# A change to a kernel

A Trainium2 kernel in raw Bass. Each change is traced through the code before it is run; then its result is given, and at the end why.

## The inputs

From the reference program:

~~~python
kernel_name = 'mk_adaln_ffn_d1_seqx_r4_560e10'
~~~

The reference program's inputs, by name, type and shape:

~~~text
x: float32 [16, 256, 256]
condB_zX: float32 [16]
condB_zY: float32 [16]
condB_zR: float32 [16]
L0_ffn_ln1_w: float32 [256]
L0_ffn_ln1_b: float32 [256]
L0_ffn_in_proj_w: float32 [768, 256]
L0_ffn_in_proj_b: float32 [768]
L0_ffn_out_proj_w: float32 [256, 256]
L0_ffn_out_proj_b: float32 [256]
L0_ffn_ln2_w: float32 [256]
L0_ffn_ln2_b: float32 [256]
L0_ffn_router_w: float32 [8, 256]
L0_ffn_w1: float32 [8, 256, 512]
L0_ffn_w2: float32 [8, 512, 256]
~~~

## The kernel

This version passes the check below. Parts that the changes do not touch are left out, as marked.

~~~python
from contextlib import ExitStack
import concourse.bass as bass
from concourse import mybir
P = 128
F32 = mybir.dt.float32
F32R = mybir.dt.float32r
BF16 = mybir.dt.bfloat16
I32 = mybir.dt.int32
U32 = mybir.dt.uint32
ALU = mybir.AluOpType
ACT = mybir.ActivationFunctionType
AX = mybir.AxisListType.X
EPS = 1e-5
def adaln_moe_block(nc, x, zX, zY, zR, ln1_w, ln1_b, in_w, in_b, out_w, out_b, ln2_w, ln2_b,
                    router_w, w1, w2, out):
    S, B, H = x.shape
    NH, D = 16, H // 16
# ... lines 18 to 24 stand in the diff
    NPV = 3
    ctx = ExitStack()
    with ctx:
        def sb(name, shape, dt=F32):
            return ctx.enter_context(nc.sbuf_tensor(name, shape, dt))
        def psum(name):
            return ctx.enter_context(nc.psum_tensor(name, [P, 512], F32))
        def sem(name):
            return ctx.enter_context(nc.semaphore(name))
        def pair(name):
# ... lines 35 to 48 stand in the diff
        wqkv = sb("wqkv", [P, HC, 3 * H])
# ... lines 50 to 64 left out
        qk_prod = sb("qk_prod", [P, 2, TP * H])
# ... lines 66 to 68 left out
        x1 = sb("x1", [P, 2, H])
# ... lines 70 to 83 stand in the diff
        xT_hi = sb("xT_hi", [P, HC, P], F32R)
# ... lines 85 to 87 left out
        y = sb("y", [P, 2, H])
# ... lines 89 to 103 stand in the diff
        w1raw = kv[:, 8:16, :]
# ... lines 105 to 107 left out
        gbuf = kv[:, 0:2 * NC, :].rearrange("p (i k) h -> p i k h", k=2)
# ... lines 109 to 135 stand in the diff
        @block.sync
        def _(sp):
            def col(a):
# ... lines 139 to 165 left out
            def stage_w1(e):
                if e >= 2:
                    sp.wait_ge(s["w1_lo_ready"], e - 1)
                sp.dma_start(w1raw[:, 4 * (e % 2):4 * (e % 2) + 4, :].rearrange("p (k u) h -> p k (u h)", k=HC),
                             w1[e].rearrange("(k p) f -> p k f", p=P)).then_inc(w1_staged[e % 2], 16)
            stage_w1(0)
# ... lines 172 to 195 stand in the diff
                if 2 <= g + 3 < E:
                    stage_w1(g + 3)
# ... lines 198 to 206 stand in the diff
                                 w2[e].rearrange("(k p) h -> p k h", p=P)).then_inc(s["w2_in"], 16)
# ... lines 208 to 243 stand in the diff
                if g >= NC:
                    sp.wait_ge(s["out_ready"], g - NC + 1)
                sp.dma_start(x1buf[:, i, :], x1_d[:, g, :]).then_inc(base_in[i], 16)
                sp.dma_start(xbuf[:, i, :], x[p, c * P:(c + 1) * P, :]).then_inc(base_in[i], 16)
            def combine_out(g):
                c, p = half_of(g)
# ... lines 250 to 269 stand in the diff
            for i in range(NC):
# ... lines 271 to 281 stand in the diff
                               pattern=[[-1, P]], channel_multiplier=1).then_inc(s["const_ready"], 1)
            pool.wait_ge(s["z_in"], 16 * 3)
            link(pool.tensor_tensor(alpha[:, 0, :], z[:, 0, :], z[:, 1, :], ALU.add))
            link(pool.tensor_scalar(alpha[:, 0, :], alpha[:, 0, :], -2.0, None, ALU.mult))
            link(pool.tensor_tensor(alpha[:, 0, :], alpha[:, 0, :], z[:, 2, :], ALU.add))
            pool.tensor_scalar(alpha[:, 1, :], z[:, 2, :], -1.0, None, ALU.mult).then_inc(s["alpha_ready"], 1)
            def later_constants():
                link(pool.memset(ones_b[:, :], 1.0))
# ... lines 290 to 297 stand in the diff
                    pool.wait_ge(s["bias_lo_in"], 16)
                pool.wait_ge(s["w1_hi_ready"], e + 1)
                part = slice(e * HC * F, (e + 1) * HC * F)
                pool.tensor_tensor(w1_lo[:, part], w1raw[:, 4 * (e % 2):4 * (e % 2) + 4, :].rearrange("p a h -> p (a h)"),
                                   w1_hi[:, part].bitcast(F32), ALU.subtract).then_inc(s["w1_lo_ready"], 1)
# ... lines 303 to 308 left out
            def diffuse(g):
# ... lines 310 to 314 left out
                pool.tensor_tensor(d, d, xud[:, i, 1, :], ALU.add).then_inc(s["du_ready"], 1)
            def deviation(g, k):
                pool.wait_ge(s[("stats1", "stats2")[k]], g + 1)
# ... lines 318 to 385 stand in the diff
            def flat(t):
# ... lines 387 to 421 left out
            def turned_in(j):
                act.wait_ge(s["x_tr"], j + 1)
                affine(xT, b_x, 1).then_inc(s["xT_sb"], 1)
                act.wait_ge(s["xT_sb"], j + 1)
                act.activation(flat(xT_hi), xT[:, :], ACT.Copy).then_inc(s["xT_hi_sb"], 1)
# ... lines 427 to 432 left out
            def store(j, i):
                act.wait_ge(s["y_sb"], j + 1)
                act.dma_start(ys_d[bass.ds(j * P, P), :], y[:, i, :]).then_inc(y_out[i], 16)
            def result(j):
                act.wait_ge(s["y_ready"], j + 1)
# ... lines 438 to 464 stand in the diff
                act.activation(q[:, g % 2, :], b_qk[:, 0:H], ACT.Copy).then_inc(s["qkv_sb"], 1)
                if p == 8:
                    act.wait_ge(s["w1_lo_ready"], E)
                if p == 0 and g > 0:
                    act.wait_ge(s["sc_ready"], g)
                act.activation(kv[:, p, :], b_qk[:, H:2 * H], ACT.Copy).then_inc(s["qkv_sb"], 1)
# ... lines 471 to 476 stand in the diff
                    if g - 1 >= 1:
                        act.wait_ge(s["o_ready"], g - 1)
                    act.activation(flat(aT), b_at[:, 0:H], ACT.Copy).then_inc(s["aT_sb"], 1)
                if g - 2 >= 0:
# ... lines 481 to 483 left out
                    affine(flat(h2T), b_tr, 1).then_inc(s["h2T_sb"], 1)
                if g == -3:
                    scale(0)
                    setup()
# ... lines 488 to 494 stand in the diff
                    act.activation(pr[:, 0:n], sc[:, 0:n], ACT.Exp, scale=SCALE).then_inc(s["exp_ready"], 1)
                if 0 < g + 3 < G:
                    scale(g + 3)
                if 0 <= g + 1 < G and not early:
# ... lines 499 to 505 stand in the diff
                        act.wait_ge(s["params_in"], 16 * 4)
                    if g + 2 >= 1:
                        act.wait_ge(s["qkv_ready"], g + 2)
# ... lines 509 to 538 stand in the diff
            def tick(ins):
                count[0] += 1
                ins.then_inc(s["dve_chain"], 1)
                return count[0]
            def need(n):
                dve.wait_ge(s["dve_chain"], n)
            def link(ins):
                need(tick(ins))
            def spread(col, n, m):
                return col.rearrange("p (n o) -> p n o", o=1).to_broadcast([P, n, m])
# ... lines 549 to 559 left out
            def low(j):
                dve.wait_ge(s["xT_hi_sb"], j + 1)
                dve.tensor_tensor(xT_lo[:, :, :].rearrange("p k b -> p (k b)"), xT[:, :],
                                  xT_hi[:, :, :].rearrange("p k b -> p (k b)").bitcast(F32), ALU.subtract).then_inc(s["xT_lo_sb"], 1)
            def result(j):
# ... lines 565 to 631 stand in the diff
                    d = du[:, (g + 2) % DU, :]
                    dve.wait_ge(s["du_ready"], g + 3)
                    st = tick(dve.bn_stats(small[:, 48:54], d))
# ... lines 635 to 640 left out
                if 0 <= g < G:
# ... lines 642 to 645 left out
                    made, summed = [], []
# ... lines 647 to 670 left out
                if 0 <= g < G:
                    need(summed[-1])
                    most = tick(dve.tensor_reduce(small[:, 0:NH], scv, AX, ALU.max))
# ... lines 674 to 689 left out
                if 0 <= g < G:
# ... lines 691 to 695 left out
                    def value_products(m):
                        t0, t1 = m * TP, min(T, m * TP + TP)
                        at = PIECES[g] + m
                        if at >= NPV:
                            dve.wait_ge(s["pv_used"], at - NPV + 1)
                        ins = dve.tensor_tensor(pv_prod[:, at % NPV, 0:(t1 - t0) * H].rearrange("p (t n d) -> p t n d", n=NH, d=D),
# ... lines 702 to 715 left out
                    last = value_products(0)
                    for m in range(1, NPIECE[g]):
                        if T - m * TP == 1 and last is not None:
                            add_pairs(m - 1, last)
                            last = None
                        this = value_products(m)
                        if last is not None:
                            add_pairs(m - 1, last)
                        last = this
                    if last is not None:
# ... lines 726 to 757 stand in the diff
            pe.wait_ge(s["const_ready"], 1)
            pe.wait_ge(s["win_in"], 16 * 3)
            for k in range(HC):
                for bank, t0 in (((b_x, b_h), (b_t, b_y))[k][0], 0), (((b_x, b_h), (b_t, b_y))[k][1], 4):
                    for t in range(4):
                        mm = pe.transpose(bank[:, t * P:(t + 1) * P], wraw[:, t0 + t, k * P:(k + 1) * P], ident[:, :])
                    mm.then_inc(s["wT_ready"], 1)
            for k in range(HC):
# ... lines 766 to 772 stand in the diff
                    mm = pe.transpose(b_x[:, k * P:(k + 1) * P], xin[:, i, k * P:(k + 1) * P], ident[:, :])
                mm.then_inc(s["x_tr"], 1)
            def expert(j):
                return pe.value_load(tab[0:1, bass.ds(j, 1)], min_val=0, max_val=E - 1)
# ... lines 777 to 789 left out
            def down(j, e):
# ... lines 791 to 793 left out
                for k in range(FC):
# ... lines 795 to 819 stand in the diff
                if g + 4 < G:
                    pe.wait_ge(s["hT_sb"], g + 5)
# ... lines 822 to 830 stand in the diff
                    if g - 2 >= 1:
                        pe.wait_ge(s["lg_sb"], g - 2)
# ... lines 833 to 843 left out
                if 0 <= g + 1 < G:
# ... lines 845 to 852 left out
                    for bank, a, b in ((b_qk, 0, 2 * H), (b_v, 2 * H, 3 * H)):
                        pe.matmul(bank[:, 0:b - a], ones_r[:, :], bias[:, a:b], start=True, stop=False)
# ... lines 855 to 862 stand in the diff
# ... lines 863 to 868 left out
                if 0 <= g < G:
# ... lines 870 to 872 left out
                    for m in range(NPIECE[g]):
                        at = PIECES[g] + m
                        n = rows_left(g, min(TP, T - m * TP))
                        pe.wait_ge(s["pv_piece"], at + 1)
                        for t in range(n):
                            for k in range(HC):
                                lo = t * H + k * P
                                mm = pe.matmul(b_at[:, k * P:(k + 1) * P], pv_prod[:, at % NPV, lo:lo + P], ident[:, :],
                                               start=(m == 0 and t == 0 and k == 0), stop=(m == NPIECE[g] - 1 and t == n - 1),
                                               skip_group_check=True)
# ... lines 883 to 916 stand in the diff
# ... lines 917 to 930 left out
~~~

## The check

Each version is built for the chip and then run in the instruction-level simulator with its race detector on. The run must end, and the outputs must be finite and agree with the reference within bounds. A version can fail by a data race, a semaphore race, a deadlock, NaN or inf, wrong values, a read of memory that it has not written, or a refusal by the build. The simulator fills memory that was never written with NaN and refuses most reads of bytes that still belong to an earlier tile.

## Change 1, to the kernel above

~~~diff
--- before.py
+++ after.py
@@ -18,7 +18,13 @@
     E, _, F = w1.shape
     HC, FC = H // P, F // P
     G = B // P * S
-    TILES = 2 * S + E - 1
+    ENDS = (12, 24, G)
+    GROUPS = [range(a, b) for a, b in zip((0,) + ENDS, ENDS)]
+    NG = len(GROUPS)
+    GMAX = max(len(r) for r in GROUPS)
+    NTILES = [2 * len(r) + E - 1 for r in GROUPS]
+    FIRST = [sum(NTILES[:r]) for r in range(NG + 1)]
+    ALL = FIRST[NG]
     SCALE = float(D) ** -0.5
     DU = 5
     TP = 4
@@ -35,14 +41,14 @@
             return [sem(f"{name}{i}") for i in range(2)]
         hn2_d = nc.dram_tensor("hn2_d", [P, G, H], F32).ap()
         x1_d = nc.dram_tensor("x1_d", [P, G, H], F32).ap()
-        xs_d = nc.dram_tensor("xs_d", [2 * TILES * P, H], F32).ap()
-        ys_d = nc.dram_tensor("ys_d", [2 * TILES * P, H], F32).ap()
+        xs_d = nc.dram_tensor("xs_d", [ALL * P, H], F32).ap()
+        ys_d = nc.dram_tensor("ys_d", [ALL * P, H], F32).ap()
         ident = sb("ident", [P, P])
         ones_r = sb("ones_r", [2, P], F32R)
         lower = sb("lower", [P, P], BF16)
         ones_b = sb("ones_b", [P, P], BF16)
-        iota_i = sb("iota_i", [P, TILES], I32)
-        iota_t = sb("iota_t", [P, TILES])
+        iota_i = sb("iota_i", [P, max(NTILES)], I32)
+        iota_t = sb("iota_t", [P, max(NTILES)])
         ln = sb("ln", [P, 4, HC])
         z = sb("z", [P, 3, S])
         alpha = sb("alpha", [P, 2, S])
@@ -70,14 +76,16 @@
         small = sb("small", [P, 64])
         mv = sb("mv", [P, 2, 2])
         rstd = sb("rstd", [P, 3])
-        logits = sb("logits", [P, S, E])
+        logits = sb("logits", [P, G, E])
+        gates = sb("gates", [P, G, 2])
         top8 = sb("top8", [P, G, 8])
-        idx8 = sb("idx8", [P, S, 8], U32)
-        idxf = sb("idxf", [P, S, 2])
+        idx8 = sb("idx8", [P, G, 8], U32)
+        idxf = sb("idxf", [P, 2, GMAX])
         smalli = sb("smalli", [P, 8], I32)
-        chosen = sb("chosen", [P, S * E], BF16)
-        slot = sb("slot", [P, 2, G], U32)
-        tab = sb("tab", [P, 2 * TILES], I32)
+        chosen = sb("chosen", [P, GMAX * E], BF16)
+        slot_row = sb("slot_row", [P, 2, G], U32)
+        tab = sb("tab", [P, ALL], I32)
+        zeros = sb("zeros", [P, H])
         rows = sb("rows", [P, 2, H])
         xin = sb("xin", [P, 2, H])
         xT = sb("xT", [P, HC * P])
@@ -89,15 +97,16 @@
         b_tr, b_qk, b_v, b_at, b_x, b_h, b_t, b_y = [psum(n) for n in
             ("b_tr", "b_qk", "b_v", "b_at", "b_x", "b_h", "b_t", "b_y")]
         names = """const_ready params_in z_in win_in bias_in wT_ready wT_sb wr_sb bias_split bias_lo_in alpha_ready
-            w1_hi_ready w1_lo_ready w2_in zero_ready zero_done
+            w1_hi_ready w1_lo_ready w2_in zero_ready
             sums_ready scaled du_ready stats1 stats2 rstd1 rstd2 xhat1 xhat2 hT_ready hT_sb h2T_ready h2T_sb
             qkv_ready qkv_sb sc_ready exp_ready pv_piece pv_used aT_sb o_ready x1_ready lg_ready lg_sb
-            rt_sub rt_exp rt_m rt_cum slots_ready
+            rt_sub rt_exp rt_m rt_cum rt_cum_sb slots_ready
             x_tr xT_sb xT_hi_sb xT_lo_sb h_ready gelu_done hT2_ready hmT_sb y_ready y_sb
             out_ready dve_chain pool_chain""".split()
         s = {n: sem(n) for n in names}
         w1_staged, x_in, x1_stored, hn2_stored, rows_in, scattered, xin_in, y_out = [pair(n) for n in
             ("w1_staged", "x_in", "x1_stored", "hn2_stored", "rows_in", "scattered", "xin_in", "y_out")]
+        zero_done = [sem(f"zero_done{i}") for i in range(NG)]
         NC = 4
         gathered, base_in, stored = [[sem(f"{n}{i}") for i in range(NC)] for n in ("gathered", "base_in", "stored")]
         wraw = kv[:, 0:8, :]
@@ -109,27 +118,37 @@
         x1buf = kv[:, 8:8 + NC, :]
         xbuf = kv[:, 12:12 + NC, :]
         obuf = kv[:, 16:16 + NC, :]
-        rt = qk_prod[:, 0, 0:4 * S * E].rearrange("p (a n) -> p a n", a=4)
         NPIECE = [(g % S) // TP + 1 for g in range(G)]
         PIECES = [sum(NPIECE[:g]) for g in range(G + 1)]
-        ROUTE0 = S + 1
-        SCATTER = {ROUTE0 + 1: range(0, 6), ROUTE0 + 2: range(6, 12), ROUTE0 + 3: range(12, S)}
-        PLACES = {2: (0, 2), 3: (0, 1, 3)}
+        NPLACES = 2 + S // TP
+        ROUTE = {GROUPS[r][-1] + 2: r for r in range(NG - 1)}
+        SCATTER = {}
+        for g, r in ROUTE.items():
+            for i, step in enumerate(GROUPS[r]):
+                SCATTER[g + 1 + i // NPLACES, i % NPLACES] = step
+        PLACES = {0: (), 1: (0,), 2: (0, 2), 3: (0, 1, 3), 4: (0, 1, 3, 4)}
+        COUNTS = dict(zip(range(S, G + 2), [2, 2, 2, 2, 2, 2, 3, 3, 3, 3, 3, 2, 4, 4, 4, 4, 1, 1]))
         SLOTS = {}
         at = -1
-        for g, k in zip(range(ROUTE0 + 4, G), [2, 2, 2, 3, 3, 3, 3, 3, 3, 3]):
+        for g, k in COUNTS.items():
             for place in PLACES[k]:
                 SLOTS[g, place] = at
                 at += 1
-        LEFT = range(at, TILES)
-        NPLACES = 2 + S // TP
+        LEFT = range(at, ALL)
+        TAIL = LEFT[2]
+        COMBINE = FIRST[NG - 1] + 2
+        def group_of(j):
+            return [r for r in range(NG) if j >= FIRST[r]][-1]
         QKV_EARLY = 6
-        ZT = 6
-        ZEROS = [(t, min(ZT, 2 * TILES - t)) for t in range(0, 2 * TILES, ZT)]
+        ZT = 5
+        ZEROS = [(t, min(ZT, FIRST[r + 1] - t), r) for r in range(NG) for t in range(FIRST[r], FIRST[r + 1], ZT)]
         ZERO_FROM = 2
-        W2_FROM = 8
+        W2_FROM = 6
         def rows_left(g, n):
             return n - n // 2 if g >= S else n
+        LOOPS = (ALL - 2 - (TAIL + 2)) // 2
+        def rt(i, n, k=1):
+            return qk_prod[:, 0, i * GMAX * E:(i * GMAX + k * n) * E]
         def half_of(g):
             return g // S, g % S
         block = ctx.enter_context(nc.Block())
@@ -172,24 +191,34 @@
             stage_w1(1)
             sp.wait_ge(s["bias_split"], 2)
             sp.dma_start(bias[1:2, :].bitcast(F32), blo.bitcast(F32)).then_inc(s["bias_lo_in"], 16)
-            def tile_in(j, i, waits=True):
-                if waits:
+            def tile_in(j):
+                if j in FIRST:
+                    for i in range(2):
+                        sp.wait_ge(scattered[i], 32 * len([g for g in range(ENDS[group_of(j)]) if g % 2 == i]))
+                if j >= 2:
                     sp.wait_ge(s["x_tr"], j - 1)
-                sp.dma_start(xin[:, i, :], xs_d[bass.ds(j * P, P), :]).then_inc(xin_in[i], 16)
+                sp.dma_start(xin[:, j % 2, :], xs_d[j * P:(j + 1) * P, :]).then_inc(xin_in[j % 2], 16)
             def rows_back(g):
                 i = g % 2
+                sp.wait_ge(hn2_stored[i], 16 * (g // 2 + 1))
                 if g >= 2:
                     sp.wait_ge(scattered[i], 32 * (g // 2))
                 sp.dma_start(rows[:, i, :], hn2_d[:, g, :]).then_inc(rows_in[i], 16)
-            def slot_at(g, place):
-                t = SLOTS.get((g, place))
-                if t == -1:
-                    for i in range(2):
-                        sp.wait_ge(scattered[i], 16 * S)
-                    tile_in(0, 0, False)
-                    tile_in(1, 1, False)
-                if t is not None and t + 3 < TILES:
-                    tile_in(t + 3, (t + 3) % 2)
+            def slot(j):
+                if j == -1:
+                    tile_in(0)
+                    tile_in(1)
+                if j + 3 < ALL:
+                    tile_in(j + 3)
+            def place(g, n):
+                if (g, n) in SLOTS:
+                    slot(SLOTS[g, n])
+                if (g, n) in SCATTER:
+                    step = SCATTER[g, n]
+                    if step == 0:
+                        rows_back(0)
+                        rows_back(1)
+                    rows_back(step + 2)
             for g in range(-3, G + 2):
                 if 2 <= g + 4 < G:
                     load(g + 4)
@@ -198,9 +227,9 @@
                 if 0 <= g - ZERO_FROM < len(ZEROS):
                     if g == ZERO_FROM:
                         sp.wait_ge(s["zero_ready"], 1)
-                    t, n = ZEROS[g - ZERO_FROM]
+                    t, n, r = ZEROS[g - ZERO_FROM]
                     sp.dma_start(xs_d[t * P:(t + n) * P, :].rearrange("(t p) h -> p t h", p=P),
-                                 rows[:, 0:1, :].to_broadcast([P, n, H])).then_inc(s["zero_done"], 16)
+                                 zeros[:, :].rearrange("p (o h) -> p o h", o=1).to_broadcast([P, n, H])).then_inc(zero_done[r], 16)
                 if 0 <= g - W2_FROM < E:
                     e = g - W2_FROM
                     sp.dma_start(w2_s[:, e * FC * H:(e + 1) * FC * H].rearrange("p (k h) -> p k h", k=FC),
@@ -208,36 +237,19 @@
                 if g - 2 >= 0:
                     sp.wait_ge(s["xhat2"], g - 1)
                     sp.dma_start(hn2_d[:, g - 2, :], hn[:, 1, g % 2, :]).then_inc(hn2_stored[g % 2], 16)
-                slot_at(g, 0)
+                place(g, 0)
                 if 0 <= g - 1 < G:
                     sp.wait_ge(s["x1_ready"], g)
                     sp.dma_start(x1_d[:, g - 1, :], x1[:, (g - 1) % 2, :]).then_inc(x1_stored[(g - 1) % 2], 16)
-                for r in SCATTER.get(g, ()):
-                    if r == 0:
-                        sp.wait_ge(s["zero_done"], 16 * len(ZEROS))
-                        for i in range(2):
-                            sp.wait_ge(hn2_stored[i], 16 * (S // 2))
-                    rows_back(r)
-                for place in range(1, NPLACES):
-                    slot_at(g, place)
-            for i in range(2):
-                sp.wait_ge(hn2_stored[i], 16 * S)
-            later = [t + 3 for t in LEFT if t + 3 < TILES]
-            for j in later[:3]:
-                tile_in(j, j % 2)
-            for r in range(S):
-                rows_back(S + r)
-                if r % 2 == 1 and later[3:]:
-                    j = later.pop(3)
-                    tile_in(j, j % 2)
-            for j in later[3:]:
-                tile_in(j, j % 2)
-            for i in range(2):
-                sp.wait_ge(scattered[i], 32 * S)
-            J = TILES
-            tile_in(J, J % 2)
-            tile_in(J + 1, (J + 1) % 2)
-            tile_in(J + 2, J % 2)
+                for n in range(1, NPLACES):
+                    place(g, n)
+            left = list(LEFT)
+            while left[0] < TAIL:
+                slot(left.pop(0))
+            for step in GROUPS[NG - 1]:
+                if step + 2 < G:
+                    rows_back(step + 2)
+                slot(left.pop(0))
             def combine_in(g):
                 c, p = half_of(g)
                 i = g % NC
@@ -250,20 +262,15 @@
                 sp.wait_ge(s["out_ready"], g + 1)
                 sp.dma_start(out[p, c * P:(c + 1) * P, :], obuf[:, g % NC, :]).then_inc(stored[g % NC], 16)
             for i in range(2):
-                sp.wait_ge(x1_stored[i], 16 * S)
+                sp.wait_ge(x1_stored[i], 16 * (G // 2))
+            while left[0] < COMBINE:
+                slot(left.pop(0))
             sp.wait_ge(s["pv_piece"], PIECES[G])
             for g in range(NC):
                 combine_in(g)
-            for g in range(S):
-                with sp.Fori(0, 1) as n:
-                    for i in range(2):
-                        tile_in(n * 2 + (J + 3 + 2 * g + i), (J + 1 + i) % 2)
-                if g >= 1:
-                    combine_in(g - 1 + NC)
-                    combine_out(g - 1)
-            for t in range(2 * S + 3, TILES):
-                tile_in(J + t, (J + t) % 2)
-            for g in range(S - 1, G):
+            for g in range(G):
+                if left:
+                    slot(left.pop(0))
                 if g + NC < G:
                     combine_in(g + NC)
                 combine_out(g)
@@ -271,11 +278,11 @@
                 sp.wait_ge(stored[i], 16 * (G // NC))
         @block.gpsimd
         def _(pool):
-            n = [0]
+            links = [0]
             def link(ins):
-                n[0] += 1
+                links[0] += 1
                 ins.then_inc(s["pool_chain"], 1)
-                pool.wait_ge(s["pool_chain"], n[0])
+                pool.wait_ge(s["pool_chain"], links[0])
             link(pool.memset(rstd[:, 2:3], -0.5))
             link(pool.memset(ident[:, :], 0.0))
             pool.affine_select(out=ident[:, :], in_=ident[:, :], compare_op=ALU.not_equal, fill=1.0, base=0,
@@ -290,8 +297,8 @@
                 pool.affine_select(out=lower[:, :], in_=ones_b[:, :], compare_op=ALU.is_gt, fill=0.0, base=0,
                                    pattern=[[1, P]], channel_multiplier=-1).then_inc(s["const_ready"], 1)
                 pool.memset(ones_r[:, :].bitcast(F32), 1.0).then_inc(s["const_ready"], 1)
-                pool.memset(rows[:, 0, :], 0.0).then_inc(s["zero_ready"], 1)
-                link(pool.iota(iota_i[:, :], [[1, TILES]], base=0, channel_multiplier=0))
+                pool.memset(zeros[:, :], 0.0).then_inc(s["zero_ready"], 1)
+                link(pool.iota(iota_i[:, :], [[1, max(NTILES)]], base=0, channel_multiplier=0))
                 pool.tensor_copy(iota_t[:, :], iota_i[:, :]).then_inc(s["const_ready"], 1)
             def w1_low(e):
                 if e == E - 1:
@@ -318,68 +325,64 @@
                 link(pool.tensor_scalar(rstd[:, k:k + 1], mv[:, k, 1:2], EPS, None, ALU.add))
                 pool.tensor_tensor(rstd[:, k:k + 1], rstd[:, k:k + 1], rstd[:, 2:3], ALU.pow).then_inc(s[("rstd1", "rstd2")[k]], 1)
             def scatter(g):
+                for r in range(NG):
+                    if g == GROUPS[r][0]:
+                        pool.wait_ge(s["slots_ready"], r + 1)
+                        pool.wait_ge(zero_done[r], 16 * len([t for t in ZEROS if t[2] == r]))
                 pool.wait_ge(rows_in[g % 2], 16 * (g // 2 + 1))
                 for k in range(2):
-                    pool.indirect_dma_start(xs_d, bass.IndirectOffsetOnAxis(ap=slot[:, k, g:g + 1], axis=0),
+                    pool.indirect_dma_start(xs_d, bass.IndirectOffsetOnAxis(ap=slot_row[:, k, g:g + 1], axis=0),
                                             rows[:, g % 2, :], None).then_inc(scattered[g % 2], 16)
             def gather(g):
                 i = g % NC
                 if g >= NC:
                     pool.wait_ge(s["out_ready"], g - NC + 1)
                 for k in range(2):
-                    pool.indirect_dma_start(gbuf[:, i, k, :], None, ys_d[0:(g // S + 1) * TILES * P, :],
-                                            bass.IndirectOffsetOnAxis(ap=slot[:, k, g:g + 1], axis=0)).then_inc(gathered[i], 16)
+                    pool.indirect_dma_start(gbuf[:, i, k, :], None, ys_d[0:FIRST[[r for r in range(NG) if g in GROUPS[r]][0] + 1] * P, :],
+                                            bass.IndirectOffsetOnAxis(ap=slot_row[:, k, g:g + 1], axis=0)).then_inc(gathered[i], 16)
             def low(j):
                 pool.wait_ge(s["xT_hi_sb"], j + 1)
                 pool.tensor_tensor(xT_lo[:, :, :].rearrange("p k b -> p (k b)"), xT[:, :],
                                    xT_hi[:, :, :].rearrange("p k b -> p (k b)").bitcast(F32), ALU.subtract).then_inc(s["xT_lo_sb"], 1)
-            def slot_at(g, place):
-                t = SLOTS.get((g, place))
-                if t == -1:
+            def slot(j):
+                if j == -1:
                     low(0)
-                if t is not None:
-                    low(t + 2)
+                if j + 2 < ALL:
+                    low(j + 2)
+            def place(g, n):
+                if (g, n) in SLOTS:
+                    slot(SLOTS[g, n])
+                if (g, n) in SCATTER:
+                    scatter(SCATTER[g, n])
             for g in range(-3, G + 2):
                 if 0 <= g + 2 < G:
                     deviation(g + 2, 0)
                 if g + 3 < G:
                     neighbours(g + 3)
-                slot_at(g, 0)
+                place(g, 0)
                 if 0 <= g - 1 < G:
                     deviation(g - 1, 1)
-                slot_at(g, 1)
-                slot_at(g, 2)
+                place(g, 1)
+                place(g, 2)
                 if g + 3 < G:
                     diffuse(g + 3)
                 if g == -3:
                     later_constants()
                 if 0 <= g + 1 < E:
                     w1_low(g + 1)
-                if g == ROUTE0 + 1:
-                    pool.wait_ge(s["slots_ready"], 1)
-                    pool.wait_ge(s["zero_done"], 16 * len(ZEROS))
-                for place in range(3, NPLACES):
-                    slot_at(g, place)
-                for r in SCATTER.get(g, ()):
-                    scatter(r)
-            later = [t + 2 for t in LEFT if t + 2 < TILES]
-            for j in later[:3]:
-                low(j)
-            pool.wait_ge(s["slots_ready"], 2)
-            for r in range(S):
-                scatter(S + r)
-                if r % 2 == 1 and later[3:]:
-                    low(later.pop(3))
-            for j in later[3:]:
-                low(j)
-            pool.wait_ge(y_out[0], 16 * ((TILES + 1) // 2))
-            pool.wait_ge(y_out[1], 16 * (TILES // 2))
+                for n in range(3, NPLACES):
+                    place(g, n)
+            for j in LEFT:
+                if j < TAIL:
+                    slot(j)
+            for g in GROUPS[NG - 1]:
+                scatter(g)
             pool.wait_ge(s["pv_piece"], PIECES[G])
-            for g in range(S):
-                gather(g)
-            pool.wait_ge(y_out[0], 16 * TILES)
-            pool.wait_ge(y_out[1], 16 * TILES)
-            for g in range(S, G):
+            for g in range(G):
+                if g in (GROUPS[0][0], GROUPS[NG - 1][0]):
+                    n = FIRST[NG - 1] if g == 0 else ALL
+                    pool.wait_ge(y_out[0], 16 * ((n + 1) // 2))
+                    pool.wait_ge(y_out[1], 16 * (n // 2))
                 gather(g)
         @block.scalar
         def _(act):
@@ -438,27 +441,24 @@
                 if j >= 2:
                     act.wait_ge(y_out[j % 2], 16 * (j // 2))
                 act.activation(y[:, j % 2, :], b_y[:, 0:H], ACT.Copy).then_inc(s["y_sb"], 1)
-            def slot_of(t, c=0):
-                j = c * TILES + t
-                if t == -1:
-                    turned_in(j + 1)
-                if t >= 0:
+            def slot(j):
+                if j == -1:
+                    turned_in(0)
+                else:
                     turned_h(j)
-                if t >= 1 and c == 0:
+                if 0 <= j - 1 < TAIL:
                     result(j - 1)
-                if t + 1 < TILES:
+                if j + 1 < ALL:
                     gelu(j + 1)
-                if t >= 1:
+                if j >= 1:
                     store(j - 1, (j - 1) % 2)
-                if t + 2 < TILES:
+                if j + 2 < ALL:
                     turned_in(j + 2)
-                if t == TILES - 1:
-                    if c == 0:
-                        result(j)
+                if j == ALL - 1:
                     store(j, j % 2)
-            def slot_at(g, place):
-                if (g, place) in SLOTS:
-                    slot_of(SLOTS[g, place])
+            def place(g, n):
+                if (g, n) in SLOTS:
+                    slot(SLOTS[g, n])
             def queries_keys_values(g):
                 p = g % S
                 act.wait_ge(s["qkv_ready"], g + 1)
@@ -471,6 +471,11 @@
                 if p == 0 and g > 0:
                     act.wait_ge(s["pv_piece"], PIECES[g])
                 act.activation(kv[:, S + p, :], b_v[:, 0:H], ACT.Copy).then_inc(s["qkv_sb"], 1)
+            def odds(r):
+                n = len(GROUPS[r])
+                act.wait_ge(s["rt_sub"], r + 1)
+                act.activation(rt(1, n)[:, 0:2 * n], rt(1, n)[:, 0:2 * n], ACT.Exp)
+                act.activation(rt(0, n), rt(0, n), ACT.Exp).then_inc(s["rt_exp"], 1)
             for g in range(-3, G + 2):
                 if 0 <= g - 1 < G:
                     act.wait_ge(s["pv_used"], PIECES[g])
@@ -488,7 +493,7 @@
                 early = g >= 0 and QKV_EARLY <= g % S < S - 1
                 if early:
                     queries_keys_values(g + 1)
-                slot_at(g, 0)
+                place(g, 0)
                 if 0 <= g < G:
                     n = NH * (g % S + 1)
                     act.wait_ge(s["sc_ready"], g + 1)
@@ -499,7 +504,7 @@
                     queries_keys_values(g + 1)
                 if 0 <= g + 2 < E:
                     w1_high(g + 2)
-                slot_at(g, 1)
+                place(g, 1)
                 if 0 <= g + 2 < G:
                     act.wait_ge(s["hT_ready"], g + 3)
                     if g == -2:
@@ -509,30 +514,25 @@
                     affine(flat(hT), b_tr, 0).then_inc(s["hT_sb"], 1)
                 if g - 2 >= 0:
                     act.wait_ge(s["lg_ready"], g - 1)
-                    if (g - 2) == S:
-                        act.wait_ge(s["rt_sub"], 1)
-                    act.activation(logits[:, (g - 2) % S, :], b_tr[:, H:H + E], ACT.Copy).then_inc(s["lg_sb"], 1)
-                for place in range(2, NPLACES):
-                    slot_at(g, place)
-                if g == ROUTE0:
-                    act.wait_ge(s["rt_sub"], 1)
-                    act.activation(rt[:, 0, :], rt[:, 0, :], ACT.Exp).then_inc(s["rt_exp"], 1)
-            act.wait_ge(s["rt_sub"], 2)
-            act.activation(rt[:, 0, :], rt[:, 0, :], ACT.Exp).then_inc(s["rt_exp"], 1)
-            for t in LEFT:
-                slot_of(t)
-            slot_of(-1, 1)
-            slot_of(0, 1)
-            J = TILES
-            with act.Fori(0, (TILES - 3) // 2) as n:
+                    act.activation(logits[:, g - 2, :], b_tr[:, H:H + E], ACT.Copy).then_inc(s["lg_sb"], 1)
+                for n in range(2, NPLACES):
+                    place(g, n)
+                if g in ROUTE:
+                    odds(ROUTE[g])
+            for j in LEFT[:1]:
+                slot(j)
+            odds(NG - 1)
+            for j in range(LEFT[1], TAIL + 2):
+                slot(j)
+            with act.Fori(0, LOOPS) as n:
                 for i in range(2):
-                    j = n * 2 + (J + 1 + i)
+                    j = n * 2 + (TAIL + 2 + i)
                     turned_h(j)
-                    store(j - 1, (J + i) % 2)
                     gelu(j + 1)
+                    store(j - 1, (TAIL + 1 + i) % 2)
                     turned_in(j + 2)
-            slot_of(TILES - 2, 1)
-            slot_of(TILES - 1, 1)
+            for j in range(TAIL + 2 + 2 * LOOPS, ALL):
+                slot(j)
         @block.vector
         def _(dve):
             count = [0]
@@ -565,67 +565,84 @@
                 dve.wait_ge(s["y_ready"], j + 1)
                 dve.wait_ge(y_out[j % 2], 16 * (j // 2))
                 dve.tensor_copy(y[:, j % 2, :], b_y[:, 0:H]).then_inc(s["y_sb"], 1)
-            def slot_of(t):
-                j = TILES + t
-                if t == -1:
-                    low(j + 1)
-                if t + 2 < TILES:
+            def slot(j):
+                if j + 2 < ALL:
                     low(j + 2)
-                if t >= 0:
-                    result(j)
-            def route(c):
-                A, Bv, Cv, Dv = [rt[:, i, :].rearrange("p (g e) -> p g e", e=E) for i in range(4)]
-                col = small[:, 0:S]
-                link(dve.tensor_reduce(col, logits[:, :, :], AX, ALU.max))
-                dve.tensor_tensor(A, logits[:, :, :], spread(col, S, E), ALU.subtract).then_inc(s["rt_sub"], 1)
-                dve.wait_ge(s["rt_exp"], c + 1)
+                result(j)
+            def top(g):
+                dve.wait_ge(s["lg_sb"], g + 1)
+                n = tick(dve.max(top8[:, g, :], logits[:, g, :]))
+                return n, g
+            def top_index(n_g):
+                n, g = n_g
+                need(n)
+                return tick(dve.max_index(idx8[:, g, :], top8[:, g, :], logits[:, g, :]))
+            def route(r, last):
+                g0, n = GROUPS[r][0], len(GROUPS[r])
+                g1 = g0 + n
+                oh = rt(0, n, 2).rearrange("p (k g e) -> p k g e", k=2, e=E)
+                both = rt(2, n, 2)
+                cum, tot, Cv, Dv = [x.rearrange("p (g e) -> p g e", e=E) for x in
+                                    (both[:, 0:n * E], both[:, n * E:2 * n * E], rt(4, n), rt(5, n))]
+                need(last)
+                link(dve.tensor_copy(idxf[:, :, 0:n].rearrange("p k g -> p g k"), idx8[:, g0:g1, 0:2]))
+                io = iota_t[:, 0:E].rearrange("p (o e) -> p o e", o=1).to_broadcast([P, n, E])
+                for k in range(2):
+                    last = dve.tensor_tensor(oh[:, k], io, idxf[:, k, 0:n].rearrange("p (g o) -> p g o", o=1).to_broadcast([P, n, E]),
+                                             ALU.is_equal)
+                link(last)
+                dve.tensor_tensor(chosen[:, 0:n * E].rearrange("p (g e) -> p g e", e=E), oh[:, 0], oh[:, 1],
+                                  ALU.add).then_inc(s["rt_m"], 1)
+                dve.wait_ge(s["rt_cum"], r + 1)
+                dve.tensor_copy(both, b_tr[:, 0:2 * n * E]).then_inc(s["rt_cum_sb"], 1)
+                dve.wait_ge(s["rt_cum_sb"], r + 1)
+                src, dst, step = tot, Cv, 1
+                while step < n:
+                    dve.tensor_copy(dst[:, 0:step, :], src[:, 0:step, :])
+                    link(dve.tensor_tensor(dst[:, step:n, :], src[:, step:n, :], src[:, 0:n - step, :], ALU.add))
+                    src, dst, step = dst, (Dv if dst is Cv else Cv), 2 * step
+                ones, nt, endt, first = [small[:, 8 * i:8 * i + 8] for i in range(4)]
+                nti = smalli[:, 0:8]
+                link(dve.tensor_scalar(nti, src[:, n - 1, :], float(P - 1), None, ALU.add))
+                dve.memset(ones, 1.0)
+                last = tick(dve.tensor_scalar(nti, nti, 7, None, ALU.arith_shift_right))
+                link(dve.tensor_tensor(dst, src, tot, ALU.subtract))
+                dve.tensor_copy(nt, nti)
+                link(dve.tensor_tensor(dst, dst, cum, ALU.add))
+                link(dve.tensor_tensor_scan(endt, ones, nt, 0.0, ALU.mult, ALU.add))
+                tiles = NTILES[r]
+                tt = qk_prod[:, 1, 0:tiles * E].rearrange("p (t e) -> p t e", e=E)
+                te = qk_prod[:, 1, tiles * E:tiles * (E + 1)]
+                last = tick(dve.tensor_tensor(first, endt, nt, ALU.subtract))
+                made = tick(dve.tensor_tensor(tt, spread(iota_t[:, 0:tiles], tiles, E),
+                                              endt.rearrange("p (o e) -> p o e", o=1).to_broadcast([P, tiles, E]), ALU.is_ge))
+                need(last)
+                last = tick(dve.tensor_scalar(first, first, float(P), float(FIRST[r] * P), ALU.mult, ALU.add))
+                need(made)
+                made = tick(dve.tensor_reduce(te, tt, AX, ALU.add))
+                need(last)
+                last = tick(dve.tensor_tensor(dst, dst, first.rearrange("p (o e) -> p o e", o=1).to_broadcast([P, n, E]), ALU.add))
+                need(made)
+                made = tick(dve.tensor_scalar(te, te, float(E - 1), None, ALU.min))
+                need(last)
+                for k in range(2):
+                    last = tick(dve.tensor_tensor(oh[:, k], oh[:, k], dst, ALU.mult))
+                need(made)
+                dve.tensor_copy(tab[:, FIRST[r]:FIRST[r + 1]], te)
+                need(last)
+                link(dve.tensor_reduce(idxf[:, :, 0:n], oh, AX, ALU.add))
+                dve.tensor_copy(slot_row[:, :, g0:g1], idxf[:, :, 0:n]).then_inc(s["slots_ready"], 1)
+                lg, most = logits[:, g0:g1, :], top8[:, g0:g1, 0:1]
+                A = rt(0, n).rearrange("p (g e) -> p g e", e=E)
+                g2 = rt(1, n)[:, 0:2 * n].rearrange("p (g k) -> p g k", k=2)
+                col = rt(5, n)[:, 0:n]
+                dve.wait_ge(s["slots_ready"], r + 1)
+                dve.tensor_tensor(g2, top8[:, g0:g1, 0:2], most.to_broadcast([P, n, 2]), ALU.subtract)
+                dve.tensor_tensor(A, lg, most.to_broadcast([P, n, E]), ALU.subtract).then_inc(s["rt_sub"], 1)
+                dve.wait_ge(s["rt_exp"], r + 1)
                 link(dve.tensor_reduce(col, A, AX, ALU.add))
                 link(dve.reciprocal(col, col))
-                link(dve.tensor_tensor(A, A, spread(col, S, E), ALU.mult))
-                for g in range(S):
-                    last = dve.max(top8[:, c * S + g, :], A[:, g, :])
-                link(last)
-                for g in range(S):
-                    last = dve.max_index(idx8[:, g, :], top8[:, c * S + g, :], A[:, g, :])
-                link(last)
-                link(dve.tensor_copy(idxf[:, :, :], idx8[:, :, 0:2]))
-                io = iota_t[:, 0:E].rearrange("p (o e) -> p o e", o=1).to_broadcast([P, S, E])
-                for k, oh in ((0, A), (1, Bv)):
-                    last = dve.tensor_tensor(oh, io, idxf[:, :, k:k + 1].to_broadcast([P, S, E]), ALU.is_equal)
-                link(last)
-                dve.tensor_tensor(chosen[:, :].rearrange("p (g e) -> p g e", e=E), A, Bv, ALU.add).then_inc(s["rt_m"], 1)
-                dve.wait_ge(s["rt_cum"], c + 1)
-                bank = (b_x, b_tr)[c]
-                cum, tot = [bank[:, i * S * E:(i + 1) * S * E].rearrange("p (g e) -> p g e", e=E) for i in range(2)]
-                link(dve.tensor_copy(Cv, tot))
-                src, dst, step = Cv, Dv, 1
-                while step < S:
-                    dve.tensor_copy(dst[:, 0:step, :], src[:, 0:step, :])
-                    link(dve.tensor_tensor(dst[:, step:S, :], src[:, step:S, :], src[:, 0:S - step, :], ALU.add))
-                    src, dst, step = dst, src, 2 * step
-                ones, nt, endt, first = [small[:, 8 * i:8 * i + 8] for i in range(4)]
-                nti = smalli[:, 0:8]
-                link(dve.tensor_scalar(nti, src[:, S - 1, :], float(P - 1), None, ALU.add))
-                link(dve.tensor_scalar(nti, nti, 7, None, ALU.arith_shift_right))
-                dve.memset(ones, 1.0)
-                link(dve.tensor_copy(nt, nti))
-                link(dve.tensor_tensor_scan(endt, ones, nt, 0.0, ALU.mult, ALU.add))
-                link(dve.tensor_tensor(first, endt, nt, ALU.subtract))
-                link(dve.tensor_scalar(first, first, float(P), float(c * TILES * P), ALU.mult, ALU.add))
-                link(dve.tensor_tensor(dst, src, tot, ALU.subtract))
-                link(dve.tensor_tensor(dst, dst, cum, ALU.add))
-                link(dve.tensor_tensor(dst, dst, first.rearrange("p (o e) -> p o e", o=1).to_broadcast([P, S, E]), ALU.add))
-                for k, oh in ((0, A), (1, Bv)):
-                    link(dve.tensor_tensor(oh, oh, dst, ALU.mult))
-                    link(dve.tensor_reduce(idxf[:, :, k], oh, AX, ALU.add))
-                    link(dve.tensor_copy(slot[:, k, c * S:(c + 1) * S], idxf[:, :, k]))
-                tt = qk_prod[:, 1, 0:TILES * E].rearrange("p (t e) -> p t e", e=E)
-                te = qk_prod[:, 1, TILES * E:TILES * (E + 1)]
-                link(dve.tensor_tensor(tt, spread(iota_t[:, :], TILES, E),
-                                       endt.rearrange("p (o e) -> p o e", o=1).to_broadcast([P, TILES, E]), ALU.is_ge))
-                link(dve.tensor_reduce(te, tt, AX, ALU.add))
-                link(dve.tensor_scalar(te, te, float(E - 1), None, ALU.min))
-                dve.tensor_copy(tab[:, c * TILES:(c + 1) * TILES], te).then_inc(s["slots_ready"], 1)
+                link(dve.tensor_tensor(gates[:, g0:g1, :], g2, spread(col, n, 2), ALU.mult))
             for g in range(-3, G + 2):
                 T = g % S + 1
                 if 0 <= g + 2 < G:
@@ -726,32 +743,34 @@
                         add_pairs(NPIECE[g] - 1, last)
                 if 0 <= g - 1 < G:
                     unit(x1[:, (g - 1) % 2, :], g - 1, 1)
-                if g == ROUTE0:
-                    dve.wait_ge(s["const_ready"], 4)
-                    dve.wait_ge(s["lg_sb"], S)
-                    route(0)
-            dve.wait_ge(s["lg_sb"], G)
-            route(1)
-            slot_of(-1)
-            slot_of(0)
+                if 0 <= g - 2 < G:
+                    last = top_index(top(g - 2))
+                if g in ROUTE:
+                    if ROUTE[g] == 0:
+                        dve.wait_ge(s["const_ready"], 4)
+                    route(ROUTE[g], last)
+            route(NG - 1, last)
             def combine(g):
                 i = g % NC
                 dve.wait_ge(base_in[i], 32 * (g // NC + 1))
                 link(dve.tensor_tensor(x1buf[:, i, :], x1buf[:, i, :], xbuf[:, i, :], ALU.add))
                 dve.wait_ge(gathered[i], 32 * (g // NC + 1))
-                link(dve.scalar_tensor_tensor(out=x1buf[:, i, :], in0=gbuf[:, i, 0, :], scalar=top8[:, g, 0:1],
+                link(dve.scalar_tensor_tensor(out=x1buf[:, i, :], in0=gbuf[:, i, 0, :], scalar=gates[:, g, 0:1],
                                               in1=x1buf[:, i, :], op0=ALU.mult, op1=ALU.add))
                 if g >= NC:
                     dve.wait_ge(stored[i], 16 * (g // NC))
-                dve.scalar_tensor_tensor(out=obuf[:, i, :], in0=gbuf[:, i, 1, :], scalar=top8[:, g, 1:2],
+                dve.scalar_tensor_tensor(out=obuf[:, i, :], in0=gbuf[:, i, 1, :], scalar=gates[:, g, 1:2],
                                          in1=x1buf[:, i, :], op0=ALU.mult, op1=ALU.add).then_inc(s["out_ready"], 1)
-            for g in range(S):
-                for t in range(2 * g + 1, 2 * g + 3):
-                    slot_of(t)
-                combine(g)
-            for t in range(2 * S + 1, TILES):
-                slot_of(t)
-            for g in range(S, G):
+            left = list(range(TAIL, ALL))
+            while left[0] < COMBINE:
+                slot(left.pop(0))
+            for g in range(G):
+                if g < GROUPS[NG - 1][0]:
+                    while left and left[0] <= COMBINE + g:
+                        slot(left.pop(0))
+                else:
+                    while left:
+                        slot(left.pop(0))
                 combine(g)
         @block.tensor
         def _(pe):
@@ -766,7 +785,7 @@
                 mm = pe.transpose(b_at[:, k * E:(k + 1) * E], wrraw[:, k * P:(k + 1) * P], ident[0:E, 0:E])
             mm.then_inc(s["wT_ready"], 1)
             def turn_in(j, i, loads):
-                pe.wait_ge(xin_in[i], 16 * loads)
+                pe.wait_ge(xin_in[i], loads * 16)
                 if not (isinstance(j, int) and j == 0):
                     pe.wait_ge(s["xT_sb"], j)
                 for k in range(HC):
@@ -795,25 +814,26 @@
                     mm = pe.matmul(b_y[:, 0:H], hmT[:, k * P:(k + 1) * P], w2_s[:, bass.ds(e * (FC * H) + k * H, H)],
                                    start=(k == 0), stop=(k == FC - 1))
                 mm.then_inc(s["y_ready"], 1)
-            def slot_of(t, c=0):
-                j = c * TILES + t
-                if t == -1:
-                    pe.wait_ge(s["slots_ready"], c + 1)
-                    if c == 0:
-                        pe.wait_ge(s["w1_lo_ready"], E)
-                        pe.wait_ge(s["w2_in"], 16 * E)
-                    turn_in(j + 1, (j + 1) % 2, (j + 1) // 2 + 1)
-                if t + 1 < TILES:
-                    e_next = expert(j + 1)
-                if t >= 0:
+            def next_expert(j):
+                if j in FIRST:
+                    pe.wait_ge(s["slots_ready"], group_of(j) + 1)
+                return expert(j)
+            def slot(j):
+                if j == -1:
+                    pe.wait_ge(s["w1_lo_ready"], E)
+                    pe.wait_ge(s["w2_in"], 16 * E)
+                    turn_in(0, 0, 1)
+                if j + 1 < ALL:
+                    e_next = next_expert(j + 1)
+                if j >= 0:
                     turn_h(j)
-                if t + 1 < TILES:
+                if j + 1 < ALL:
                     up(j + 1, e_next)
-                if t >= 0:
+                if j >= 0:
                     e = expert(j)
-                if t + 2 < TILES:
+                if j + 2 < ALL:
                     turn_in(j + 2, (j + 2) % 2, (j + 2) // 2 + 1)
-                if t >= 0:
+                if j >= 0:
                     down(j, e)
             def router(g):
                 pe.wait_ge(s["h2T_sb"], g + 1)
@@ -822,9 +842,15 @@
                 for k in range(HC):
                     mm = pe.matmul(b_tr[:, H:H + E], h2T[:, k, :], wr[:, k * E:(k + 1) * E], start=(k == 0), stop=(k == HC - 1))
                 mm.then_inc(s["lg_ready"], 1)
-            def slot_at(g, place):
-                if (g, place) in SLOTS:
-                    slot_of(SLOTS[g, place])
+            def place(g, n):
+                if (g, n) in SLOTS:
+                    slot(SLOTS[g, n])
+            def count_tokens(r):
+                n = len(GROUPS[r])
+                pe.wait_ge(s["rt_m"], r + 1)
+                pe.matmul(b_tr[:, 0:n * E], lower[:, :], chosen[:, 0:n * E], start=True, stop=True)
+                pe.matmul(b_tr[:, n * E:2 * n * E], ones_b[:, :], chosen[:, 0:n * E], start=True, stop=True).then_inc(s["rt_cum"], 1)
+                pe.wait_ge(s["rt_cum_sb"], r + 1)
             for g in range(-2, G + 2):
                 if g - 2 >= 0:
                     pe.wait_ge(s["xhat2"], g - 1)
@@ -855,8 +881,8 @@
                         for k in range(HC):
                             mm = pe.matmul(bank[:, 0:b - a], hT[:, k, :], wqkv[:, k, a:b], start=False, stop=(k == HC - 1))
                     mm.then_inc(s["qkv_ready"], 1)
-                slot_at(g, 0)
-                slot_at(g, 1)
+                place(g, 0)
+                place(g, 1)
                 if 0 <= g + 2 < G:
                     pe.wait_ge(s["xhat1"], g + 3)
                     if g - 2 >= 0:
@@ -883,34 +909,26 @@
                         mm.then_inc(s["pv_used"], 1)
                         if m == 0 and g - 2 >= 0:
                             router(g - 2)
-                        slot_at(g, 2 + m)
+                        place(g, 2 + m)
                 if g - 2 >= 0 and g >= G:
                     router(g - 2)
-                if g == ROUTE0:
-                    pe.wait_ge(s["rt_m"], 1)
-                    pe.matmul(b_x[:, 0:S * E], lower[:, :], chosen[:, :], start=True, stop=True)
-                    pe.matmul(b_x[:, S * E:2 * S * E], ones_b[:, :], chosen[:, :], start=True, stop=True).then_inc(s["rt_cum"], 1)
-            for t in LEFT[:2]:
-                slot_of(t)
-            pe.wait_ge(s["rt_m"], 2)
-            pe.matmul(b_tr[:, 0:S * E], lower[:, :], chosen[:, :], start=True, stop=True)
-            pe.matmul(b_tr[:, S * E:2 * S * E], ones_b[:, :], chosen[:, :], start=True, stop=True).then_inc(s["rt_cum"], 1)
-            for t in LEFT[2:]:
-                slot_of(t)
-            slot_of(-1, 1)
-            slot_of(0, 1)
-            J = TILES
-            with pe.Fori(0, (TILES - 3) // 2) as n:
+                if g in ROUTE:
+                    count_tokens(ROUTE[g])
+            slot(LEFT[0])
+            count_tokens(NG - 1)
+            for j in range(LEFT[1], TAIL + 2):
+                slot(j)
+            with pe.Fori(0, LOOPS) as n:
                 for i in range(2):
-                    j = n * 2 + (J + 1 + i)
+                    j = n * 2 + (TAIL + 2 + i)
                     e_next = expert(j + 1)
                     turn_h(j)
                     up(j + 1, e_next)
                     e = expert(j)
-                    turn_in(j + 2, (J + 1 + i) % 2, n + ((J + 3 + i) // 2 + 1))
+                    turn_in(j + 2, (TAIL + i) % 2, n + ((TAIL + 4 + i) // 2 + 1))
                     down(j, e)
-            slot_of(TILES - 2, 1)
-            slot_of(TILES - 1, 1)
+            for j in range(TAIL + 2 + 2 * LOOPS, ALL):
+                slot(j)
 _INS = ["x", "condB_zX", "condB_zY", "condB_zR", "L0_ffn_ln1_w", "L0_ffn_ln1_b", "L0_ffn_in_proj_w",
         "L0_ffn_in_proj_b", "L0_ffn_out_proj_w", "L0_ffn_out_proj_b", "L0_ffn_ln2_w", "L0_ffn_ln2_b",
         "L0_ffn_router_w", "L0_ffn_w1", "L0_ffn_w2"]
~~~

### Trace

1. The diff in order.
   - Constants: ENDS, GROUPS, NTILES, FIRST and ALL replace TILES.
   - DRAM and SBUF: xs_d and ys_d become ALL*P rows; iota, logits, idx8, idxf, chosen and tab are resized; slot is renamed slot_row; gates and zeros are new.
   - Semaphores: rt_cum_sb is new and zero_done becomes three.
   - Schedule: ROUTE, SCATTER, COUNTS, SLOTS, TAIL, COMBINE, ZEROS, W2_FROM and the function rt.
   - Sync: tile_in, rows_back, place and the tail. Pool: zeros, scatter, gather, low.
   - Scalar: slot, odds, logits by step, Fori from TAIL+2.
   - Vector: top, top_index, a new route, gates, combine.
   - Tensor: next_expert, count_tokens in b_tr, Fori.

2. Numbers. The 18 entries of COUNTS fit range(S, G+2) with S=16, G=32. HC=2, H=256 and E=8 fit the code. GROUPS are 0-11, 12-23, 24-31. NTILES=[31,31,23], FIRST=[0,31,62,85], ALL=85. COUNTS sums to 47, so SLOTS holds -1..45, LEFT=46..84, TAIL=48, COMBINE=64, LOOPS=33//2=16. Worst padding for 12 steps is 24+7=31 tiles and for 8 steps 16+7=23, so every row fits.

3. Does every engine visit every place? Tensor reaches place 2+m only for m < NPIECE[g]. g=22 has NPIECE 2 and uses (0,1,3), so m=1 exists. g=28..31 have NPIECE 4 and use (0,1,3,4), so m=2 exists. g=32 and 33 use place 0, outside the piece loop. All streams that call `place` see the same slots.

4. Scatter of group 0: ROUTE is {13:0, 25:1}. Step 0 is at (14,0): sync runs rows_back(0), (1), (2), and the last waits `scattered[0]` >= 32. Pool at (14,0) runs scatter(0) after slots_ready 1 and zero_done[0] >= 112. Its seven zero DMAs were issued at g=2..8. Step 11 at (15,5) calls rows_back(13), and hn2 of 13 is stored at sync g=15 before place 0. Step 23 at (27,5) calls rows_back(25), stored at g=27 likewise. Group 1 zeros are issued at 9..15, group 2 at 16..20, before their scatters. No cycle.

5. Scatter against other traffic in xs_d. Tile reads of one group now run beside scatters of the next, in disjoint rows. In the old tail, tile_in of first-half tiles also ran beside second-half scatters with nothing ordering them. The only new pair is with zero DMAs of later groups, also disjoint rows. tile_in(0), (31), (62) wait for 192, 384 and 512 on each parity, which are 6, 12 and 16 steps times 32.

6. b_tr in count_tokens: can Tensor write it while Scalar reads it? router(g-2) waited `hT_sb` >= g+3, the read of step g+2. rt_m comes after Vector's top(g-2), which waited lg_sb for the logits read. Vector's copy of `b_tr[:, 0:2 * n * E]` covers at most 192 columns, and Tensor waits rt_cum_sb before anything else. The two start=True matmuls write disjoint columns; by the Trainium skill's PSUM page the second clears bits, not data, and neither is accumulated onto.

7. Route buffers, n=12: oh 0:192, both 192:384, Cv 384:480, Dv 480:576, all within 1024. tt and te end at 279 in the other half. n=8: oh 0:128, both 192:320, Cv 384:448, Dv 480:544. g2 at 96:112 falls in old oh, whose last reader was linked. The scan with n=12 goes Cv, Dv, Cv, Dv, leaving src=Dv and dst=Cv; with n=8 src=Cv, dst=Dv. The tuple assignment uses the old dst, so they never coincide.

8. Same-engine reads in route, since the Trainium skill says the DRAIN that follows every Vector op does not make a read after write safe. `first` is waited through last, tt and te through made, and both oh products precede need(last) before the reduce. idxf is linked before slot_row. The last top_index tick covers idx8. Closed.

9. odds: the exp of g2 carries no increment, but the exp of A after it does. The skill gives ScalarE a strict FIFO queue. Vector waits rt_exp, sums A, inverts, and multiplies g2. exp(top-max)/sum equals the old top softmax values, and order by logits is the same order. Values hold.

10. Handover at 48. Scalar result runs for j-1 < 48, so 47 is last, in slot(48); Vector starts with result(48). Pool's last low is 49; Vector's slot(48) starts with low(50). Scalar's Fori covers 50..81, then slots 82..84. Store parity (49+i)%2 fits j-1. Tensor's turn_in has parity i and loads n+27, which equals (52+2n+i)//2+1.

11. Fori has no slots_ready 3 wait: is expert(62) ordered? It is read at j=61. turn_in(62) at j=60 waited xin_in, issued by sync after all scatters, which Pool issued after slots_ready 3. The tab copy precedes that increment on Vector. Ordered.

12. Last route, any cycle? Tensor count_tokens(2) follows slot(46), which needs tile 48 (issued at sync slot 45) and low(47). Scalar does slot(46), then odds. Vector's route raises rt_m before count_tokens, and slots_ready 3 and rt_sub 3 before odds. Pool runs low(48), low(49), then scatter(24). Sync's rows_back(26) waits for that scatter, with tiles 49 and 50 already issued. Tensor and Scalar proceed through slot 47 in the meantime. No cycle.

13. Combine. Vector combine(g) follows slot(64+g), needing tile 66+g, issued at sync slot(63+g). Pool waits 31*16 on both parities at g=0 for 62 tiles, and 43*16 and 42*16 at g=24. Vector finishes slot 84 at g=20, before it needs gather(24). Gather ranges end at FIRST[1], FIRST[2] and ALL, never above stored tiles.

14. zeros is written by Pool before zero_ready. const_ready reaches 4 before route(0). SBUF growth is about 2.2 KiB; the total cannot be formed. W2 loads start two steps earlier; the allocation of w2_s is in left-out lines.

15. Weighing: the riskiest new access is the count in b_tr in mid-loop, closed by `pe.wait_ge(s["rt_cum_sb"], r + 1)` and the earlier hT_sb and lg_sb waits. Residual risk is in unseen allocation. The forecast is a pass.

Verdict before the run: it passes the check (chance of passing: 80 in 100).

### Result

The version passed the check.

## Why change 1 passed

A near version deadlocked:

~~~text
DeadlockException: Deadlock detected!
simulate(): machine quiescent with 11 timeline(s) still parked — deadlock:
  Core 0: PL waits for ACT, ACT waits for PE, PE waits for SP, SP waits for PL.
  The program has branches, so an instruction said to be still to come may never run.
  Core 0: PL is stuck at I-1778 (TensorTensor, kernel.py:343): xT_hi_sb (Sem147) is 49 and must be >= 50. ACT I-3577 (Activation, kernel.py:427) would add 1, but comes 2 instructions after I-3574, where ACT is stuck; 5 more instructions would add to it.
[cut]
~~~

From that version to this one:

~~~diff
--- before.py
+++ after.py
@@ -245,4 +245,6 @@
                     place(g, n)
             left = list(LEFT)
+            while left[0] < TAIL:
+                slot(left.pop(0))
             for step in GROUPS[NG - 1]:
                 if step + 2 < G:
~~~

The place that the near version breaks is the tail, where sync must feed tiles and refill `rows` by turns.

After the main loop `LEFT` starts at 46 and `TAIL` is 48. Pool runs its slots 46 and 47 first, which are `low(48)` and `low(49)`, and only then `scatter(24)`. `low(49)` waits `xT_hi_sb` >= 50, so tile 49 must be loaded. Sync issues tile 49 in `slot(46)`. In the passing version `while left[0] < TAIL:` runs `slot(46)` and `slot(47)`, issuing tiles 49 and 50, before `rows_back(26)` waits for `scattered[0]` >= 416, which includes `scatter(24)`.

The near version lacks that loop. Its first tail action is `rows_back(26)`, so sync waits for a scatter that Pool reaches only after `low(49)`. The message shows this cycle: PL waits for ACT, ACT for PE, PE for SP, SP for PL, with PL at a TensorTensor where `xT_hi_sb` is 49 and must be >= 50. The PE and SP waits are cut. They are likely `xin_in` for tile 49 and `scattered[0]`.

The rule comes from the code: in-order streams with semaphore waits must not close a cycle. The message confirms it.

The trace in hindsight. Step 12 decided it: it placed `low(48)` and `low(49)` before `scatter(24)`, and noted that `rows_back(26)` waits "with tiles 49 and 50 already issued". That is exactly the order the near version loses. The step did not name the `while left[0] < TAIL:` loop that gives it, and step 15 ranked the `b_tr` count as riskier.



Step 14 left the SBUF total and the place of `w2_s` open, since those lines are left out. The pass settles that the build fits and that the earlier W2 loads raise no fault in the simulator. Nothing here was run on a chip.

To carry over. When a kernel's tail mixes loads that feed a pipeline with buffer refills that wait on another engine, compare both engines' orders at the first tail trip. Every tile the other engine needs before it frees the buffer must be issued before the refill's wait.
